# A change to a kernel

A Trainium2 kernel in raw Bass. Each change is traced through the code before it is run; then its result is given, and at the end why.

## The inputs

From the reference program:

~~~python
kernel_name = 'mk_xattn_ffn_d1_seqx_r8_09ea27'
~~~

The reference program's inputs, by name, type and shape:

~~~text
x: float32 [16, 64, 256]
ctx_2048: float32 [16, 64, 256]
L0_xattn_w: float32 [256]
L0_xattn_u: float32 [256]
L0_ffn_gate_w: float32 [256, 32]
L0_ffn_w_gate: float32 [32, 256, 96]
L0_ffn_w_up: float32 [32, 256, 96]
L0_ffn_w_down: float32 [32, 96, 256]
~~~

## The kernel

This version passes the check below. Parts that the changes do not touch are left out, as marked.

~~~python
from contextlib import ExitStack
import concourse.bass as bass
from concourse import mybir
F32 = mybir.dt.float32
F32R = mybir.dt.float32r
BF16 = mybir.dt.bfloat16
ALU = mybir.AluOpType
ACT = mybir.ActivationFunctionType
AX = mybir.AxisListType
P = 128
TOP = 8
EPS = 1e-5
LIMIT = 60.0
SEED = 2.0 ** -56
class Chain:
    def __init__(self, engine, sem):
        self.engine, self.sem, self.count, self.turn = engine, sem, 0, None
    def add(self, instruction):
        self.count += 1
        instruction.then_inc(self.sem, 1)
        return self.count if self.turn is None else self.turn * self.per_turn + self.count
    def wait(self, value):
        self.engine.wait_ge(self.sem, value)
    def link(self, instruction):
        self.wait(self.add(instruction))
    def enter(self, turn, per_turn):
        self.turn, self.per_turn, self.entered = turn, per_turn, self.count
    def leave(self, turns):
        assert self.count - self.entered == self.per_turn, (self.count - self.entered, self.per_turn)
        self.count += (turns - 1) * self.per_turn
        self.turn = None
class Unit:
    def __init__(self, n, tile, tiles, slot, norms, capped):
        self.n, self.tile, self.tiles, self.slot = n, tile, tiles, slot
        self.first_norm, self.second_norm = norms or (None, None)
        self.capped = capped
def program(nc, x, ctx_in, decay, bonus, gate_w, w_gate, w_up, w_down, out):
    NB, S, C = x.shape
    E, _, INTER = w_gate.shape
    T = NB * S
    TILES = T // P
    HALF = T // 2
    HT = TILES // 2
    KT = C // P
    BPT = P // S
    NT = 2
    SP1 = S + 1
    CAP = 2 * (T * TOP // E)
    FT = E * INTER // P
    EG = 4
    GT = EG * INTER // P
    GF = EG * INTER
    GROUPS = E // EG
    assert GT * P == GF and CAP >= HALF and KT == 2 and GROUPS % 2 == 0
    PART = KT * GF
# ... lines 56 to 62 left out
    with ExitStack() as stack:
        def sb(name, shape, dt=F32):
            return stack.enter_context(nc.sbuf_tensor(name, shape, dt))
        def sem(name):
            return stack.enter_context(nc.semaphore(name))
# ... lines 68 to 74 left out
        table_in, table_out = sb("table_in", [P, 1]), sb("table_out", [P, 1])
        neg_half = sb("neg_half", [P, HT])
        decay_sb = sb("decay_sb", [P, KT])
        bonus_sb = sb("bonus_sb", [P, KT])
# ... lines 79 to 85 left out
        gate_lo = sb("gate_lo", [P, KT, E], F32R)
        x_sb = sb("x_sb", [P, TILES, C])
        ctx_sb = sb("ctx_sb", [P, HT, C])
        ctx_tile = sb("ctx_tile", [P, 1, C])
        x1 = sb("x1", [P, TILES, C])
        h_hi = sb("h_hi", [P, KT, T], F32R)
        h_lo = sb("h_lo", [P, KT, T], F32R)
        route = sb("route", [3 * E, T], BF16)
        counts = sb("counts", [P, E])
        def sets(name, shape, dt=F32):
            return [sb(f"{name}{i}", shape(n), dt) for i, n in enumerate((NT, NT, 1))]
        PAIRS = BPT * KT
        stats, mv = sets("stats", lambda n: [P, n, 6]), sets("mv", lambda n: [P, n, 2])
        var, rstd = sets("var", lambda n: [P, n]), sets("rstd", lambda n: [P, n])
        normed = sets("normed", lambda n: [P, n, C])
        keys, values = (sets(name, lambda n: [P, n * PAIRS, SP1]) for name in ("keys", "values"))
        state = sets("state", lambda n: [P, 2, n * PAIRS, SP1])
        num, den = (sets(name, lambda n: [P, n * PAIRS, S]) for name in ("num", "den"))
        inv = [sb(f"inv{i}", [P, NT * PAIRS, S]) for i in range(2)]
        mixed = sets("mixed", lambda n: [P, KT * n * P])
        def route_sets(name, shape, dt=F32):
            return [sb(f"{name}{i}", shape(n), dt) for i, n in enumerate((HT, 1))]
        expd, replaced, rank, wts, rest = (
            route_sets(name, lambda n: [P, n, E]) for name in ("expd", "replaced", "rank", "wts", "rest"))
        top, neg_max = route_sets("top", lambda n: [P, n, TOP]), route_sets("neg_max", lambda n: [P, n])
        top_sum = route_sets("top_sum", lambda n: [P, 2, n])
        mask = route_sets("mask", lambda n: [P, n, E], BF16)
        parts = route_sets("parts", lambda n: [P, n, 3 * E], BF16)
        tile_hi = sb("tile_hi", [P, KT, P], F32R)
        tile_lo = sb("tile_lo", [P, KT, P], F32R)
# ... lines 116 to 124 left out
        bank = [stack.enter_context(nc.psum_tensor(f"bank{i}", [P, 512], F32)) for i in range(8)]
# ... lines 126 to 134 left out
        x_landed = [sem(f"x_landed{i}") for i in range(3)]
# ... lines 136 to 139 left out
        pool_chain, dve_chain, act_chain = sem("pool_chain"), sem("dve_chain"), sem("act_chain")
# ... lines 141 to 144 left out
        var_ready, rstd_ready = sem("var_ready"), sem("rstd_ready")
        k_normed, k_turned, v_turned = sem("k_normed"), sem("k_turned"), sem("v_turned")
        keys_ready, den_ready, inv_ready = sem("keys_ready"), sem("den_ready"), sem("inv_ready")
        mixed_ready, mixed_turned = sem("mixed_ready"), sem("mixed_turned")
        h_normed, h_turned, h_hi_ready, h_lo_ready = sem("h_normed"), sem("h_turned"), sem("h_hi_ready"), sem("h_lo_ready")
# ... lines 150 to 157 left out
        first_units = [Unit(n, NT * n, NT, n, (n, n + 3), False) for n in range(2)]
        LATER = HT
        def later(n):
            return Unit(n, n + 2, 1, 2, (n * 2, n * 2 + 1), True)
        early = Unit(2, HT, 1, 2, (2, 5), True)
        first_routed = Unit(0, 0, HT, 0, None, False)
        early_routed = Unit(1, HT, 1, 1, None, True)
        def later_routed(n):
            return Unit(n - 1, n + 2, 1, 1, None, True)
        ROUTED = 1 + LATER
        TURNS = GROUPS // 2
        STEPS = GROUPS * GT
        TURN_STEPS = 2 * GT
        def raw_parts(slot, part):
            r = raw[slot][:, part, :]
            if part < 2:
                return r.rearrange("p (e k i) -> p k e i", e=EG, k=KT)
            return r
        def split_view(w, slot, part):
            v = w[slot][:, part, :]
            if part < 2:
                return v.rearrange("p (k e i) -> p k e i", e=EG, k=KT)
            return v
        def up_weight(w, slot, part, k, j):
            at = k * GF + j * P
            return w[slot][:, part, at:at + P]
        def down_weight(w, slot, j, m):
            return w[slot][:, 2, j * C:(j + 1) * C].rearrange("p (c k) -> p k c", k=KT)[:, m, :]
        block = stack.enter_context(nc.Block())
        @block.sync
        def _(sp):
            sp.dma_start(x_sb[:, 0:1, :], xt[:, 0:1, :]).then_inc(x_landed[0], 16)
            sp.dma_start(x_sb[:, NT:2 * NT, :], xt[:, NT:2 * NT, :]).then_inc(x_landed[1], 16)
            sp.dma_start(ctx_sb[:, NT:2 * NT, :], ct[:, NT:2 * NT, :]).then_inc(ctx_landed[1], 16)
            sp.dma_start(x_sb[:, HT:, :], xt[:, HT:, :]).then_inc(x_landed[2], 16)
            def load(slot, group):
                experts = bass.ds(group * EG, EG)
                for part, w in ((0, wg_dram), (1, wu_dram)):
                    sp.dma_start(raw[slot][:, part, :].rearrange("p (e n) -> p e n", e=EG),
                                 w[:, experts, :]).then_inc(raw_landed[slot], 16)
                sp.dma_start(raw[slot][:, 2, :].rearrange("p (n c) -> p n c", n=GT),
                             wd_dram[:, bass.ds(group * GT, GT), :]).then_inc(raw_landed[slot], 16)
            sp.dma_start(ctx_tile[:], ct[:, HT:HT + 1, :]).then_inc(tile_landed, 16)
            load(0, 0)
            load(1, 1)
            def load_context(n):
                sp.wait_ge(v_turned, n)
                sp.dma_start(ctx_tile[:], ct[:, bass.ds(n + 2, 1), :]).then_inc(tile_landed, 16)
            def reload(half, slot, it, group):
                done = it * 6 + (half * GROUPS + slot + 1) * 3
                sp.wait_ge(w_hi_ready, done)
                sp.wait_ge(w_lo_ready, done)
                load(slot, group)
# ... lines 211 to 219 left out
            for quarter in range(4):
                sp.wait_ge(out_ready, quarter + 1)
                tiles = slice(quarter * NT, (quarter + 1) * NT)
                sp.dma_start(ot[:, tiles, :], x1[:, tiles, :]).then_inc(out_stored, 16)
            sp.wait_ge(out_stored, 64)
        @block.gpsimd
        def _(pool):
            pool.sem_inc(t_lo_ready, 1)
            chain = Chain(pool, pool_chain)
            pool.memset(ident[:], 0.0)
            pool.memset(ident_bf[:], 0.0)
            pool.memset(expert3[:], 0.0)
            pool.memset(zeros_bf[:], 0.0)
            pool.memset(ones_bf[:], 1.0)
            chain.link(pool.memset(earlier[:], 1.0))
            pool.affine_select(out=ident[:], in_=ident[:], compare_op=ALU.not_equal, fill=1.0, base=0,
                               pattern=[[-1, P]], channel_multiplier=1).then_inc(consts_ready, 1)
            pool.affine_select(out=ident_bf[:], in_=ident_bf[:], compare_op=ALU.not_equal, fill=1.0, base=0,
                               pattern=[[-1, P]], channel_multiplier=1)
            pool.affine_select(out=earlier[:], in_=earlier[:], compare_op=ALU.is_gt, fill=0.0, base=0,
                               pattern=[[1, P]], channel_multiplier=-1)
            for part in range(3):
                chain.link(pool.affine_select(out=expert3[:], in_=expert3[:], compare_op=ALU.not_equal, fill=1.0,
                                              base=-part * E, pattern=[[-1, E]], channel_multiplier=1))
            pool.memset(neg_half[:], -0.5).then_inc(consts_ready, 1)
            def split_low(slot, part, group):
                pool.wait_ge(w_hi_ready, group * 3 + part + 1)
                if not isinstance(group, int) or group >= 2:
                    pool.wait_ge(down_done, (group - 1) * GT + 2)
                pool.tensor_tensor(split_view(wlo, slot, part), raw_parts(slot, part),
                                   split_view(whi, slot, part).bitcast(F32), ALU.subtract).then_inc(w_lo_ready, 1)
            pool.wait_ge(consts_ready, 2)
            def power(u, norm):
                pool.wait_ge(var_ready, norm + 1)
                pool.tensor_tensor(rstd[u.slot][:], var[u.slot][:], neg_half[:, 0:u.tiles], ALU.pow).then_inc(rstd_ready, 1)
            def keep_low(u):
                pool.wait_ge(h_lo_ready, u.n + 1)
                pool.tensor_copy(h_lo[:, :, bass.ds(u.tile * P, P)], tile_lo[:].bitcast(F32)).then_inc(h_lo_kept, 1)
            for u in (*first_units, early):
                power(u, u.first_norm)
            for part in range(3):
                split_low(0, part, 0)
            for u in first_units:
                power(u, u.second_norm)
            power(early, early.second_norm)
            def product_low(n, k):
                pool.wait_ge(t_hi_ready, n + 2)
                pool.wait_ge(down_done, n + 1)
                pool.tensor_tensor(t_lo[k % 2][:], t_sb[:], t_hi[k % 2][:].bitcast(F32), ALU.subtract).then_inc(t_lo_ready, 1)
            def turn(half, it, front, back, final=False):
                for k in range(TURN_STEPS):
                    if not final or k < TURN_STEPS - 1:
                        product_low(it * TURN_STEPS + (half * STEPS + k), k)
                    if front and k == 0:
                        power(front, front.first_norm)
                    if front and k == 5:
                        power(front, front.second_norm)
                    ahead = k // GT + 1
                    if ahead == 1 or not final:
                        split_low(ahead % 2, k % GT, it * 2 + (half * GROUPS + ahead))
                    if back and k == 0:
                        keep_low(back)
            with pool.Fori(0, TURNS - 1) as it:
                turn(0, it, later(it + 3), later(it + 2))
            turn(0, TURNS - 1, None, later(TURNS + 1))
            with pool.Fori(0, TURNS - 1) as it:
                turn(1, it, None, None)
            turn(1, TURNS - 1, None, None, final=True)
        @block.scalar
        def _(act):
            act.dma_start(x_sb[:, 1:NT, :], xt[:, 1:NT, :]).then_inc(x_landed[0], 16)
            act.dma_start(decay_sb[:], decay.rearrange("(p k) -> p k", k=KT)).then_inc(small_landed, 16)
            act.dma_start(bonus_sb[:], bonus.rearrange("(p k) -> p k", k=KT)).then_inc(small_landed, 16)
            act.dma_start(ctx_sb[:, 0:NT, :], ct[:, 0:NT, :]).then_inc(ctx_landed[0], 16)
            act.dma_start(gate_sb[:], gate_w.rearrange("(p k) e -> p k e", k=KT)).then_inc(gate_landed, 16)
            act.sem_inc(t_hi_ready, 1)
            act.sem_inc(silu_fetched, 1)
            chain = Chain(act, act_chain)
            def decay_factors():
                act.wait_ge(small_landed, 32)
                act.wait_ge(zeroed, 1)
                for n, table in zip((NT, 1), factors):
                    for k in range(KT):
                        rows = table[:, k * n * BPT:(k + 1) * n * BPT, 1:]
                        nc.scalar.activation(rows, rows, ACT.Exp, bias=decay_sb[:, k:k + 1]).then_inc(factors_ready, 1)
                act.wait_ge(shift_ready, 1)
                nc.scalar.activation(gain[:], near[:], ACT.Exp).then_inc(factors_ready, 1)
            def exps(u):
                act.wait_ge(k_turned if u.slot < 2 else v_turned, u.n + 1)
                per, cols = u.tiles * BPT, u.tiles * P
                for k in range(KT):
                    fr = k_ps[u.slot][:, k * cols:(k + 1) * cols].rearrange("p (b s) -> p b s", s=S)
                    last = nc.scalar.activation(keys[u.slot][:, k * per:(k + 1) * per, 1:], fr, ACT.Exp,
                                                bias=shift[:, k:k + 1])
                last.then_inc(keys_ready, 1)
            def invert():
                for u in first_units:
                    act.wait_ge(den_ready, u.n + 1)
                    chain.link(nc.scalar.activation(inv[u.slot][:], den[u.slot][:], ACT.Ln))
                    nc.scalar.activation(inv[u.slot][:], inv[u.slot][:], ACT.Exp, scale=-1.0).then_inc(inv_ready, 1)
            def spread_experts():
                act.wait_ge(consts_ready, 2)
                nc.scalar.activation(spread[:], expert3[:, :, None].to_broadcast([3 * E, E, INTER]), ACT.Copy).then_inc(tables_ready, 1)
            def take_h(u):
                act.wait_ge(h_turned, u.n + 1)
                cols = u.tiles * P
                fr = h_ps[u.slot][:, 0:KT * cols].rearrange("p (k t) -> p k t", k=KT)
                if u.slot < 2:
                    at = u.tile * P
                    nc.scalar.activation(h_hi[:, :, at:at + cols], fr, ACT.Copy).then_inc(h_hi_ready, 1)
                else:
                    nc.scalar.activation(tile_hi[:], fr, ACT.Copy).then_inc(h_hi_ready, 1)
                    act.wait_ge(h_hi_ready, u.n + 1)
                    nc.scalar.activation(h_hi[:, :, bass.ds(u.tile * P, P)], tile_hi[:].bitcast(F32), ACT.Copy)
            def route_exps(u):
                act.wait_ge(max_ready, u.n + 1)
                for t in range(u.tiles):
                    last = nc.scalar.activation(expd[u.slot][:, t, :], logits_ps[u.slot][:, t * E:(t + 1) * E], ACT.Exp,
                                                bias=neg_max[u.slot][:, t:t + 1])
                last.then_inc(expd_ready, 1)
            def take_route(u):
                act.wait_ge(parts_turned, u.n + 1)
                cols = u.tiles * P
                fr = parts_ps[u.slot][0:3 * E, 0:cols]
                nc.scalar.activation(route[:, bass.ds(u.tile * P, cols)], fr, ACT.Copy).then_inc(route_ready, 1)
            def fetch_silu(n):
                act.wait_ge(silu_fetched, n + 1)
                nc.scalar.activation(table_out[:], table_in[:], ACT.Silu).then_inc(silu_fetched, 1)
            def split_high(slot, part, group):
                act.wait_ge(raw_landed[slot], group * 24 + (48 - slot * 24))
                if not isinstance(group, int) or group >= 2:
                    act.wait_ge(down_done, (group - 1) * GT + 2)
                nc.scalar.activation(split_view(whi, slot, part), raw_parts(slot, part), ACT.Copy).then_inc(w_hi_ready, 1)
            nc.scalar.preload_act_table_set("natural_log_exp_and_others")
            decay_factors()
            for u in first_units:
                exps(u)
            act.wait_ge(gate_landed, 16)
            nc.scalar.activation(gate_hi[:], gate_sb[:], ACT.Copy).then_inc(gate_hi_ready, 1)
            for part in range(3):
                split_high(0, part, 0)
            exps(early)
            invert()
            spread_experts()
            for u in first_units:
                take_h(u)
            route_exps(first_routed)
            def step(n, k, between=None):
                act.wait_ge(g_ready, n + 1)
                act.wait_ge(t1_ready, n + 1)
                nc.scalar.activation(s_sb[:], g_ps[k % 2][:], ACT.Silu).then_inc(s_ready, 1)
                if between:
                    between()
                act.wait_ge(t_ready, n + 2)
                act.wait_ge(down_done, n + 1)
                nc.scalar.activation(t_hi[k % 2][:], t_sb[:], ACT.Copy).then_inc(t_hi_ready, 1)
            def turn(half, it, front, back, routed, first_turn=False, final=False):
                def all_exps():
                    if back:
                        route_exps(routed)
                    if front:
                        exps(front)
                    fetch_silu(it * 2)
                beside = {2: all_exps}
                if first_turn:
                    beside[0] = lambda: take_route(first_routed)
                    beside[1] = lambda: take_h(back)
                if half == 0 and not first_turn:
                    fetch_silu(it * 2 - 1)
                for k in range(TURN_STEPS):
                    step(it * TURN_STEPS + (half * STEPS + k), k, beside.get(k) if half == 0 else None)
                    if back and k == 0 and not first_turn:
                        take_h(back)
                    ahead = k // GT + 1
                    if ahead == 1 or not final:
                        split_high(ahead % 2, k % GT, it * 2 + (half * GROUPS + ahead))
                    if back and k == TURN_STEPS - 1:
                        take_route(routed)
            def take_y(half):
                act.wait_ge(down_done, (half + 1) * STEPS + 2)
                if half:
                    act.wait_ge(y_turned, 2)
                for q in range(2):
                    cols = slice(q * NT * P, (q + 1) * NT * P)
                    nc.scalar.activation(y_sb[:, 0, cols], y_ps[0][:, cols], ACT.Copy).then_inc(y_copied[0], 1)
            turn(0, 0, later(3), later(2), later_routed(2), first_turn=True)
            with act.Fori(1, TURNS - 1) as it:
                turn(0, it, later(it + 3), later(it + 2), later_routed(it + 2))
            turn(0, TURNS - 1, None, later(TURNS + 1), later_routed(TURNS + 1))
            take_y(0)
            with act.Fori(0, TURNS - 1) as it:
                turn(1, it, None, None, None)
            turn(1, TURNS - 1, None, None, None, final=True)
            take_y(1)
        @block.tensor
        def _(pe):
            def turn_kv(u):
                if u is first_units[0]:
                    pe.wait_ge(consts_ready, 1)
                pe.wait_ge(k_normed, u.n + 1)
                if u.slot < 2:
                    context = ctx_sb[:, u.tile:u.tile + u.tiles, :]
                else:
                    pe.wait_ge(tile_landed, (u.n - 1) * 16)
                    if u is not early:
                        pe.wait_ge(h_normed, u.n)
                    context = ctx_tile[:]
                for to, src, turned in ((k_ps[u.slot], normed[u.slot][:], k_turned), (v_ps[u.slot], context, v_turned)):
                    if turned is v_turned and u.slot < 2:
                        pe.wait_ge(ctx_landed[u.slot], 16)
# ... lines 430 to 435 left out
            def turn_mixed(u):
                pe.wait_ge(mixed_ready, u.n + 1)
                for t in range(u.tiles):
                    for k in range(KT):
                        at = (t * KT + k) * P
                        last = nc.tensor.transpose(mixed_ps[u.slot][:, at:at + P],
                                                   mixed[u.slot][:, (k * u.tiles + t) * P:(k * u.tiles + t + 1) * P], ident[:])
                last.then_inc(mixed_turned, 1)
            def turn_h(u):
                pe.wait_ge(h_normed, u.n + 1)
                if u.slot == 2:
                    pe.wait_ge(route_ready, u.n - 1)
                for t in range(u.tiles):
                    rows = normed[u.slot][:, t, :].rearrange("p (c k) -> p k c", k=KT)
                    for k in range(KT):
                        at = (k * u.tiles + t) * P
                        last = nc.tensor.transpose(h_ps[u.slot][:, at:at + P], rows[:, k, :], ident[:])
                last.then_inc(h_turned, 1)
            def logits(u):
                if u is first_routed:
                    pe.wait_ge(gate_ready, 1)
                for t in range(u.tiles):
                    if t % NT == 0:
                        pe.wait_ge(h_hi_ready, u.n + (t // NT + 1 if u is first_routed else 2))
                        pe.wait_ge(h_lo_ready, u.n + (t // NT + 1 if u is first_routed else 2))
                    if u is first_routed:
                        cols = slice((u.tile + t) * P, (u.tile + t + 1) * P)
# ... lines 463 to 484 left out
            def turn_parts(u):
                pe.wait_ge(parts_ready, u.n + 1)
                to = parts_ps[u.slot]
                for t in range(u.tiles):
                    last = nc.tensor.transpose(to[0:3 * E, t * P:(t + 1) * P], parts[u.slot][:, t, :], ident_bf[:])
                last.then_inc(parts_turned, 1)
            def project(n, half, part, slot, j, odd, group):
# ... lines 492 to 501 left out
                for i, (w, h, k) in enumerate(terms):
                    last = nc.tensor.matmul(ps[:], up_weight(w, slot, part, k, j), h[:, k, tokens],
                                            start=(i == 0), stop=(i == len(terms) - 1))
                last.then_inc(ready, 1)
            def weights(n, half, tile):
                pe.wait_ge(t1_ready, n + 1)
                nc.tensor.matmul(w_ps[:], spread[:].rearrange("p e i -> p (e i)")[:, bass.ds(tile * P, P)],
                                 route[:, half * HALF:(half + 1) * HALF], start=True, stop=True).then_inc(w_turned, 1)
# ... lines 510 to 522 left out
            def keep_clock(count):
                for i in range(count):
                    nc.tensor.matmul(bank[7][:], zeros_bf[:, 0:P], zeros_bf[:], start=(i == 0), stop=(i == count - 1))
            def start_sums():
                for m in range(KT):
                    nc.tensor.matmul(y_ps[m][:], zeros_bf[:, 0:P], zeros_bf[:], start=True, stop=False)
            def turn_output(half):
                if half:
                    pe.wait_ge(out_ready, 2)
                for q in range(2):
                    for k in range(KT):
                        pe.wait_ge(y_copied[k], half * 2 + q + 1)
                    for t in range(NT):
                        for k in range(KT):
                            at, token = (t * KT + k) * P, (q * NT + t) * P
                            last = nc.tensor.transpose(out_ps[q][:, at:at + P], y_sb[:, k, token:token + P], ident[:])
                    last.then_inc(y_turned, 1)
            def turn(half, it, front, back, routed, first_turn=False, last_turn=False):
                for k in range(TURN_STEPS):
                    n = it * TURN_STEPS + (half * STEPS + k)
                    slot, j = k // GT, k % GT
                    final = half == 1 and last_turn and k == TURN_STEPS - 1
                    if final:
                        weights(n, half, it * TURN_STEPS + k)
                    if half or not first_turn or k:
                        project(n, half, 1, slot, j, k % 2, it * 2 + (half * GROUPS + slot))
                    if back and first_turn and k == 1:
                        project(n + 1, half, 0, 0, 2, 0, 0)
                        turn_h(back)
                    if first_turn and k == 0:
                        pe.wait_ge(route_ready, ROUTED if half else 1)
                        if half == 0:
                            pe.wait_ge(tables_ready, 1)
                    if not final:
                        weights(n, half, it * TURN_STEPS + k)
                    if front and k == 1:
                        turn_kv(front)
                    if back and k == 1:
                        logits(routed)
                    if back and k == 3:
                        ranks(routed)
                    if front and k == 5:
                        turn_mixed(front)
                    if back and k == 5:
                        turn_parts(routed)
                    if half == 0 and first_turn and k == 0:
                        keep_clock(5)
                    elif half == 0 and first_turn and k == 1:
                        pass
                    elif k < TURN_STEPS - 1 or not last_turn:
                        project(n + 1, half, 0, (k + 1) // GT % 2, (k + 1) % GT, (k + 1) % 2,
                                it * 2 + (half * GROUPS + (k + 1) // GT))
                    elif half == 0:
                        pe.wait_ge(h_lo_kept, LATER)
                        project(n + 1, 1, 0, 0, 0, 0, GROUPS)
                    if k > 0:
                        down(n - 1, (k - 1) // GT, (k - 1) % GT, (k - 1) % 2, it * 2 + (half * GROUPS + (k - 1) // GT))
                    elif not first_turn:
                        down(n - 1, 1, GT - 1, 1, None)
                    else:
                        if half:
                            turn_output(0)
                        start_sums()
                    if back and k == 0 and not first_turn:
                        turn_h(back)
# ... lines 588 to 613 left out
            with pe.Fori(1, TURNS - 1) as it:
                turn(1, it, None, None, None)
            turn(1, TURNS - 1, None, None, None, last_turn=True)
            down(2 * STEPS - 1, 1, GT - 1, 1, None, last_step=True)
            turn_output(1)
        @block.vector
        def _(dve):
            dve.sem_inc(t1_ready, 1)
            dve.sem_inc(t_ready, 1)
            chain = Chain(dve, dve_chain)
            link = chain.link
            for table in factors:
                last = nc.vector.memset(table[:], 0.0)
# ... lines 627 to 629 left out
            nc.vector.memset(counts[:], 0.0)
            link(nc.vector.memset(table_in[:], 0.0))
            def settle():
                dve.sem_inc(settled, 1)
            def link_settled(instruction):
                chain.link(instruction)
                settle()
            def norm_stats(src, *units):
                for u in units:
                    for t in range(u.tiles):
                        last = nc.vector.bn_stats(stats[u.slot][:, t, :], src[:, u.tile + t, :])
                link_settled(last)
                for u in units:
                    for t in range(u.tiles):
                        last = nc.vector.bn_aggr(mv[u.slot][:, t, :], stats[u.slot][:, t, :])
                link(last)
                for u in units:
                    nc.vector.tensor_scalar(var[u.slot][:], mv[u.slot][:, :, 1], EPS, None, ALU.add).then_inc(var_ready, 1)
            def norm_apply(u, src, ready, norm):
                dve.wait_ge(rstd_ready, norm + 1)
                for t in range(u.tiles):
                    last = nc.vector.tensor_scalar(normed[u.slot][:, t, :], src[:, u.tile + t, :], mv[u.slot][:, t, 0:1],
                                                   rstd[u.slot][:, t:t + 1], ALU.subtract, ALU.mult)
                last.then_inc(ready, 1)
            def stats_x(u):
                dve.wait_ge(x_landed[u.slot], 32 if u.slot == 0 else 16)
                norm_stats(x_sb, u)
            def norm_x(u):
                norm_apply(u, x_sb, k_normed, u.first_norm)
            def bonus_parts():
                dve.wait_ge(small_landed, 32)
                nc.vector.tensor_scalar(near[:], bonus_sb[:], LIMIT, -LIMIT, ALU.min, ALU.max)
                link(nc.vector.tensor_scalar(shrink[:], bonus_sb[:], -1.0, 0.0, ALU.mult, ALU.min))
                nc.vector.tensor_scalar(shift[:], shrink[:], -LIMIT, None, ALU.max).then_inc(shift_ready, 1)
            def flat(a):
                return a.rearrange("p b s -> p (b s)")
            def recur(u):
                s, per = u.slot, u.tiles * BPT
                by_decay = flat(factors[0 if s < 2 else 1][:])
                dve.wait_ge(keys_ready, u.n + 1)
                dve.wait_ge(v_turned, u.n + 1)
                v = v_ps[s][:, 0:KT * u.tiles * P].rearrange("p (b s) -> p b s", s=S)
                nc.vector.tensor_scalar(values[s][:, :, 0:1], v[:, :, 0:1], SEED, None, ALU.mult)
                weighed = chain.add(nc.vector.tensor_tensor(values[s][:, :, 1:], keys[s][:, :, 1:], v, ALU.mult))
                dve.wait_ge(factors_ready, 2 * KT + 1)
                q_done = chain.add(nc.vector.tensor_tensor_scan(flat(state[s][:, 1]), by_decay, flat(keys[s][:]), 0.0, ALU.mult, ALU.add))
                chain.wait(weighed)
                p_done = chain.add(nc.vector.tensor_tensor_scan(flat(state[s][:, 0]), by_decay, flat(values[s][:]), 0.0, ALU.mult, ALU.add))
                for to, now, before, done in ((den, keys, state[s][:, 1], q_done), (num, values, state[s][:, 0], p_done)):
                    chain.wait(done)
                    for k in range(KT):
                        rows = slice(k * per, (k + 1) * per)
                        last = nc.vector.scalar_tensor_tensor(out=to[s][:, rows, :], in0=now[s][:, rows, 1:], scalar=gain[:, k:k + 1],
                                                              in1=before[:, rows, 0:S], op0=ALU.mult, op1=ALU.add)
                    if to is den and s < 2:
                        last.then_inc(den_ready, 1)
                    else:
                        done = chain.add(last)
                return done
            def invert(u, done):
                chain.wait(done)
                link(nc.vector.reciprocal(den[u.slot][:], den[u.slot][:]))
            def recur_and_invert(u):
                invert(u, recur(u))
            def mix(u):
                s = u.slot
                if s < 2:
                    y = keys[s][:, :, 1:]
                    dve.wait_ge(inv_ready, u.n + 1)
                    link(nc.vector.tensor_tensor(y, den[s][:], inv[s][:], ALU.mult))
                    link(nc.vector.scalar_tensor_tensor(out=den[s][:], in0=y, scalar=2.0, in1=inv[s][:],
                                                        op0=ALU.subtract, op1=ALU.mult))
                nc.vector.tensor_tensor(mixed[s][:].rearrange("p (b s) -> p b s", s=S), num[s][:], den[s][:],
                                        ALU.mult).then_inc(mixed_ready, 1)
            def add_mixed(*units):
                for u in units:
                    dve.wait_ge(mixed_turned, u.n + 1)
                    for t in range(u.tiles):
                        y = mixed_ps[u.slot][:, t * C:(t + 1) * C].rearrange("p (k c) -> p c k", k=KT)
                        last = nc.vector.tensor_tensor(x1[:, u.tile + t, :].rearrange("p (c k) -> p c k", k=KT),
                                                       x_sb[:, u.tile + t, :].rearrange("p (c k) -> p c k", k=KT), y,
                                                       ALU.subtract if u.slot < 2 else ALU.add)
                link_settled(last)
                norm_stats(x1, *units)
            def norm_h(u):
                norm_apply(u, x1, h_normed, u.second_norm)
            def h_low(u):
                dve.wait_ge(h_hi_ready, u.n + 1)
                cols = slice(u.tile * P, (u.tile + u.tiles) * P) if u.slot < 2 else None
                fr = h_ps[u.slot][:, 0:KT * u.tiles * P].rearrange("p (k t) -> p k t", k=KT)
                hi, lo = (h_hi[:, :, cols], h_lo[:, :, cols]) if u.slot < 2 else (tile_hi[:], tile_lo[:])
                nc.vector.tensor_tensor(lo, fr, hi.bitcast(F32), ALU.subtract).then_inc(h_lo_ready, 1)
            def largest(u):
                dve.wait_ge(logits_ready, u.n + 1)
                n = slice(0, u.tiles)
                lg = logits_ps[u.slot][:, 0:u.tiles * E].rearrange("p (n e) -> p n e", e=E)
                nc.vector.tensor_reduce(neg_max[u.slot][:, n], lg, AX.X, ALU.max, negate=True).then_inc(max_ready, 1)
            def choose(u):
# ... lines 728 to 733 left out
                for t in range(u.tiles):
                    nc.vector.match_replace(out=replaced[u.slot][:, t, :], in_to_replace=top[u.slot][:, t, :],
                                            in_values=expd[u.slot][:, t, :], imm_value=-1.0)
                link(nc.vector.reduce_sum(top_sum[u.slot][:, 0, n], top[u.slot][:, n, :], AX.X))
                nc.vector.reciprocal(top_sum[u.slot][:, 1, n], top_sum[u.slot][:, 0, n])
                nc.vector.tensor_scalar(mask[u.slot][:, n, :], replaced[u.slot][:, n, :], 0.0, None, ALU.is_lt).then_inc(mask_ready, 1)
                dve.wait_ge(mask_ready, u.n + 1)
                for t in range(u.tiles):
                    last = nc.vector.scalar_tensor_tensor(out=wts[u.slot][:, t, :], in0=expd[u.slot][:, t, :],
                                                          scalar=top_sum[u.slot][:, 1, t:t + 1], in1=mask[u.slot][:, t, :],
                                                          op0=ALU.mult, op1=ALU.mult)
                link(last)
            def weigh(u):
                s, n = u.slot, slice(0, u.tiles)
                def count():
                    dve.wait_ge(ranks_ready, u.n + 1)
                    link(nc.vector.tensor_tensor(counts[:], counts[:], ranks_ps[s][:, u.tiles * E:(u.tiles + 1) * E], ALU.add))
                if u.capped:
                    dve.wait_ge(ranks_ready, u.n + 1)
                    for t in range(u.tiles):
                        last = nc.vector.tensor_tensor(rank[s][:, t, :], ranks_ps[s][:, t * E:(t + 1) * E], counts[:], ALU.add)
                    link(last)
                    link(nc.vector.scalar_tensor_tensor(out=wts[s][:, n, :], in0=rank[s][:, n, :], scalar=float(CAP),
                                                        in1=wts[s][:, n, :], op0=ALU.is_lt, op1=ALU.mult))
                    count()
                part = [parts[s][:, n, i * E:(i + 1) * E] for i in range(3)]
                first = chain.add(nc.vector.tensor_copy(part[0], wts[s][:, n, :]))
                if not u.capped:
                    count()
                chain.wait(first)
                link(nc.vector.tensor_tensor(rest[s][:, n, :], wts[s][:, n, :], part[0], ALU.subtract))
                link(nc.vector.tensor_copy(part[1], rest[s][:, n, :]))
                nc.vector.tensor_tensor(part[2], rest[s][:, n, :], part[1], ALU.subtract).then_inc(parts_ready, 1)
            for u in first_units:
                stats_x(u)
            bonus_parts()
            for u in first_units:
                norm_x(u)
            stats_x(early)
            recur(first_units[0])
            norm_x(early)
            recur(first_units[1])
            for u in first_units:
                mix(u)
            add_mixed(*first_units)
            in_hand = recur(early)
            for u in first_units:
                norm_h(u)
            dve.wait_ge(gate_hi_ready, 1)
            nc.vector.tensor_tensor(gate_lo[:], gate_sb[:], gate_hi[:].bitcast(F32), ALU.subtract).then_inc(gate_ready, 1)
            invert(early, in_hand)
            for u in first_units:
                h_low(u)
            mix(early)
            largest(first_routed)
            choose(first_routed)
            weigh(first_routed)
            def step(n, k):
                dve.wait_ge(w_turned, n + 1)
                dve.wait_ge(s_ready, n + 1)
                dve.wait_ge(t_ready, n + 1)
                nc.vector.tensor_tensor(t1_sb[:], w_ps[:], s_sb[:], ALU.mult).then_inc(t1_ready, 1)
                dve.wait_ge(t1_ready, n + 2)
                dve.wait_ge(u_ready, n + 1)
                dve.wait_ge(t_hi_ready, n + 1)
                dve.wait_ge(t_lo_ready, n + 1)
                nc.vector.tensor_tensor(t_sb[:], u_ps[:], t1_sb[:], ALU.mult).then_inc(t_ready, 1)
            def turn(half, it, front, back, routed, first_turn=False):
                beside = {0: [(stats_x, front), (h_low, back), (norm_x, front)],
                          1: [(largest, routed)], 2: [(choose, routed)], 3: [(recur_and_invert, front)],
                          4: [(mix, front), (weigh, routed)], 5: [(add_mixed, front), (norm_h, front)]}
                if first_turn:
                    beside[0] = [(add_mixed, early), (norm_h, early)] + beside[0]
                for k in range(TURN_STEPS):
                    step(it * TURN_STEPS + (half * STEPS + k), k)
                    for stage, u in beside.get(k, []):
                        if u:
                            stage(u)
            LINKS = 20
            def take_y(half):
                dve.wait_ge(down_done, (half + 1) * STEPS + 2)
                if half:
                    dve.wait_ge(y_turned, 2)
                for q in range(2):
                    cols = slice(q * NT * P, (q + 1) * NT * P)
                    nc.vector.tensor_copy(y_sb[:, 1, cols], y_ps[1][:, cols]).then_inc(y_copied[1], 1)
            def add_output(half):
                for q in range(2):
                    dve.wait_ge(y_turned, half * 2 + q + 1)
                    for t in range(NT):
                        y = out_ps[q][:, t * C:(t + 1) * C].rearrange("p (k c) -> p c k", k=KT)
                        rows = x1[:, half * HT + q * NT + t, :].rearrange("p (c k) -> p c k", k=KT)
                        last = nc.vector.tensor_tensor(rows, rows, y, ALU.add)
                    last.then_inc(out_ready, 1)
            turn(0, 0, later(3), later(2), later_routed(2), first_turn=True)
            with dve.Fori(0, TURNS - 2) as again:
                chain.enter(again, LINKS)
                turn(0, again + 1, later(again + 4), later(again + 3), later_routed(again + 3))
            chain.leave(TURNS - 2)
            turn(0, TURNS - 1, None, later(TURNS + 1), later_routed(TURNS + 1))
            take_y(0)
            turn(1, 0, None, None, None)
# ... lines 836 to 840 left out
            dve.wait_ge(down_done, 2 * STEPS)
            nc.vector.tensor_tensor(t_lo[1][:], t_sb[:], t_hi[1][:].bitcast(F32), ALU.subtract).then_inc(t_lo_ready, 1)
            take_y(1)
            add_output(1)
_INS = ['x', 'ctx_2048', 'L0_xattn_w', 'L0_xattn_u', 'L0_ffn_gate_w', 'L0_ffn_w_gate', 'L0_ffn_w_up', 'L0_ffn_w_down']
_OUTS = [((16, 64, 256), 'float32')]
def kernel(**inputs):
# ... lines 848 to 853 left out
    for name in _INS:
        a = _np.ascontiguousarray(inputs[name])
        arrays[f"in_{name}_dram"] = a
        args.append(nc.dram_tensor(f"in_{name}_dram", a.shape, _mybir.dt.from_np(a.dtype), kind="ExternalInput").ap())
    for i, (shape, dtype) in enumerate(_OUTS):
        dt = _mybir.dt.from_np(_np.dtype(dtype))
        args.append(nc.dram_tensor(f"out_{i}_dram", shape, dt, kind="ExternalOutput").ap())
# ... lines 861 to 865 left out
~~~

## The check

Each version is built for the chip and then run in the instruction-level simulator with its race detector on. The run must end, and the outputs must be finite and agree with the reference within bounds. A version can fail by a data race, a semaphore race, a deadlock, NaN or inf, wrong values, a read of memory that it has not written, or a refusal by the build. The simulator fills memory that was never written with NaN and refuses most reads of bytes that still belong to an earlier tile.

## Change 1, to the kernel above

~~~diff
--- before.py
+++ after.py
@@ -97,6 +97,7 @@
         PAIRS = BPT * KT
         stats, mv = sets("stats", lambda n: [P, n, 6]), sets("mv", lambda n: [P, n, 2])
         var, rstd = sets("var", lambda n: [P, n]), sets("rstd", lambda n: [P, n])
+        neg_mean, offset = sets("neg_mean", lambda n: [P, n]), sets("offset", lambda n: [P, n])
         normed = sets("normed", lambda n: [P, n, C])
         keys, values = (sets(name, lambda n: [P, n * PAIRS, SP1]) for name in ("keys", "values"))
         state = sets("state", lambda n: [P, 2, n * PAIRS, SP1])
@@ -251,7 +252,13 @@
             pool.wait_ge(consts_ready, 2)
             def power(u, norm):
                 pool.wait_ge(var_ready, norm + 1)
-                pool.tensor_tensor(rstd[u.slot][:], var[u.slot][:], neg_half[:, 0:u.tiles], ALU.pow).then_inc(rstd_ready, 1)
+                if u.slot == 2 and u is not early:
+                    if norm is u.first_norm:
+                        pool.wait_ge(h_normed, u.n)
+                    else:
+                        pool.wait_ge(k_normed, u.n + 1)
+                chain.link(pool.tensor_tensor(rstd[u.slot][:], var[u.slot][:], neg_half[:, 0:u.tiles], ALU.pow))
+                pool.tensor_tensor(offset[u.slot][:], neg_mean[u.slot][:], rstd[u.slot][:], ALU.mult).then_inc(rstd_ready, 1)
             def keep_low(u):
                 pool.wait_ge(h_lo_ready, u.n + 1)
                 pool.tensor_copy(h_lo[:, :, bass.ds(u.tile * P, P)], tile_lo[:].bitcast(F32)).then_inc(h_lo_kept, 1)
@@ -312,6 +319,18 @@
                     last = nc.scalar.activation(keys[u.slot][:, k * per:(k + 1) * per, 1:], fr, ACT.Exp,
                                                 bias=shift[:, k:k + 1])
                 last.then_inc(keys_ready, 1)
+            def norm_apply(u, src, ready, norm):
+                act.wait_ge(rstd_ready, norm + 1)
+                for t in range(u.tiles):
+                    tile = u.tile + t
+                    last = nc.scalar.activation(normed[u.slot][:, t, :], src[:, bass.ds(tile, 1), :] if u.slot == 2 else src[:, tile, :],
+                                                ACT.Identity, bias=offset[u.slot][:, t:t + 1], scale=rstd[u.slot][:, t:t + 1])
+                last.then_inc(ready, 1)
+            def norm_x(u):
+                act.wait_ge(x_landed[u.slot], 32 if u.slot == 0 else 16)
+                norm_apply(u, x_sb, k_normed, u.first_norm)
+            def norm_h(u):
+                norm_apply(u, x1, h_normed, u.second_norm)
             def invert():
                 for u in first_units:
                     act.wait_ge(den_ready, u.n + 1)
@@ -353,7 +372,10 @@
             nc.scalar.preload_act_table_set("natural_log_exp_and_others")
             decay_factors()
             for u in first_units:
+                norm_x(u)
+            for u in first_units:
                 exps(u)
+            norm_x(early)
             act.wait_ge(gate_landed, 16)
             nc.scalar.activation(gate_hi[:], gate_sb[:], ACT.Copy).then_inc(gate_hi_ready, 1)
             for part in range(3):
@@ -361,6 +383,8 @@
             exps(early)
             invert()
             spread_experts()
+            for u in first_units:
+                norm_h(u)
             for u in first_units:
                 take_h(u)
             route_exps(first_routed)
@@ -382,7 +406,7 @@
                     fetch_silu(it * 2)
                 beside = {2: all_exps}
                 if first_turn:
-                    beside[0] = lambda: take_route(first_routed)
+                    beside[0] = lambda: (take_route(first_routed), norm_h(early))
                     beside[1] = lambda: take_h(back)
                 if half == 0 and not first_turn:
                     fetch_silu(it * 2 - 1)
@@ -393,6 +417,10 @@
                     ahead = k // GT + 1
                     if ahead == 1 or not final:
                         split_high(ahead % 2, k % GT, it * 2 + (half * GROUPS + ahead))
+                    if front and k == (1 if first_turn else 0):
+                        norm_x(front)
+                    if front and k == TURN_STEPS - 1:
+                        norm_h(front)
                     if back and k == TURN_STEPS - 1:
                         take_route(routed)
             def take_y(half):
@@ -644,18 +672,11 @@
                         last = nc.vector.bn_aggr(mv[u.slot][:, t, :], stats[u.slot][:, t, :])
                 link(last)
                 for u in units:
+                    nc.vector.tensor_scalar(neg_mean[u.slot][:], mv[u.slot][:, :, 0], -1.0, None, ALU.mult)
                     nc.vector.tensor_scalar(var[u.slot][:], mv[u.slot][:, :, 1], EPS, None, ALU.add).then_inc(var_ready, 1)
-            def norm_apply(u, src, ready, norm):
-                dve.wait_ge(rstd_ready, norm + 1)
-                for t in range(u.tiles):
-                    last = nc.vector.tensor_scalar(normed[u.slot][:, t, :], src[:, u.tile + t, :], mv[u.slot][:, t, 0:1],
-                                                   rstd[u.slot][:, t:t + 1], ALU.subtract, ALU.mult)
-                last.then_inc(ready, 1)
             def stats_x(u):
                 dve.wait_ge(x_landed[u.slot], 32 if u.slot == 0 else 16)
                 norm_stats(x_sb, u)
-            def norm_x(u):
-                norm_apply(u, x_sb, k_normed, u.first_norm)
             def bonus_parts():
                 dve.wait_ge(small_landed, 32)
                 nc.vector.tensor_scalar(near[:], bonus_sb[:], LIMIT, -LIMIT, ALU.min, ALU.max)
@@ -711,8 +732,6 @@
                                                        ALU.subtract if u.slot < 2 else ALU.add)
                 link_settled(last)
                 norm_stats(x1, *units)
-            def norm_h(u):
-                norm_apply(u, x1, h_normed, u.second_norm)
             def h_low(u):
                 dve.wait_ge(h_hi_ready, u.n + 1)
                 cols = slice(u.tile * P, (u.tile + u.tiles) * P) if u.slot < 2 else None
@@ -767,18 +786,13 @@
             for u in first_units:
                 stats_x(u)
             bonus_parts()
-            for u in first_units:
-                norm_x(u)
             stats_x(early)
             recur(first_units[0])
-            norm_x(early)
             recur(first_units[1])
             for u in first_units:
                 mix(u)
             add_mixed(*first_units)
             in_hand = recur(early)
-            for u in first_units:
-                norm_h(u)
             dve.wait_ge(gate_hi_ready, 1)
             nc.vector.tensor_tensor(gate_lo[:], gate_sb[:], gate_hi[:].bitcast(F32), ALU.subtract).then_inc(gate_ready, 1)
             invert(early, in_hand)
@@ -799,11 +813,11 @@
                 dve.wait_ge(t_lo_ready, n + 1)
                 nc.vector.tensor_tensor(t_sb[:], u_ps[:], t1_sb[:], ALU.mult).then_inc(t_ready, 1)
             def turn(half, it, front, back, routed, first_turn=False):
-                beside = {0: [(stats_x, front), (h_low, back), (norm_x, front)],
+                beside = {0: [(stats_x, front), (h_low, back)],
                           1: [(largest, routed)], 2: [(choose, routed)], 3: [(recur_and_invert, front)],
-                          4: [(mix, front), (weigh, routed)], 5: [(add_mixed, front), (norm_h, front)]}
+                          4: [(mix, front), (weigh, routed)], 5: [(add_mixed, front)]}
                 if first_turn:
-                    beside[0] = [(add_mixed, early), (norm_h, early)] + beside[0]
+                    beside[0] = [(add_mixed, early)] + beside[0]
                 for k in range(TURN_STEPS):
                     step(it * TURN_STEPS + (half * STEPS + k), k)
                     for stage, u in beside.get(k, []):
~~~

### Trace

1. The hunks, in order.
 - New SBUF `neg_mean` and `offset`, three slots of `[P, n]` each (n = 2, 2, 1).
 - Pool `power`: new waits on `h_normed`/`k_normed` for later units; the `pow` becomes `chain.link(...)`; a second op writes `offset` and carries the `rstd_ready` increment.
 - Scalar gains `norm_apply`, `norm_x`, `norm_h`: they read `x_sb`/`x1`, `offset`, `rstd`, write `normed`, and increment `k_normed`/`h_normed`.
 - Scalar prologue: `norm_x(first_units)`, `norm_x(early)`, `norm_h(first_units)`.
 - Scalar first turn: `norm_h(early)` joins `beside[0]`. Every turn with a front: `norm_x` at k = 0 or 1, `norm_h` at k = 5.
 - Vector `norm_stats` also writes `neg_mean`; Vector's `norm_apply`, `norm_x`, `norm_h` and their calls go.

2. Sizes. `x` is (16, 64, 256), so T = 1024, TILES = 8, HT = 4. The last later unit is `later(TURNS + 1)`, on tile TURNS+3 = 7, so TURNS = 4 and GROUPS = 8. `split_high(ahead % 2, k % GT, ...)` uses `k % GT` as one of three parts, so GT = 3 and TURN_STEPS = 6. Pool's first loop `Fori(0, TURNS - 1)` makes three trips, with fronts later(3), later(4), later(5). The new data is 40 bytes per partition, which needs no sum.

3. Vector chain count. Is `LINKS = 20` still right? The removed `norm_apply` had no link, and `neg_mean` adds none. `leave` asserts an unchanged count, so this closes.

4. `neg_mean`. It reads `mv` after `link(last)` on `bn_aggr`. The next op on the same queue, `var`, carries `var_ready`; the Trainium skill's VectorE page states that the next op does not start until the pipe empties, so `neg_mean` is finished by then unless the second op is not held, and ScalarE/VectorE queues are strict FIFO. Pool waits `var_ready >= norm + 1` and reads both. Overwriting: the second statistics of a slot follow `mixed_turned`, which follows `keys_ready`, `k_turned`, `k_normed` and `rstd_ready`, and the last is incremented by the op that read `neg_mean`. For the following unit, can `stats_x(front)` at k = 0 overwrite `neg_mean[2]` before Pool's second-norm product of the previous unit? Vector's step 0 of that turn does not name `rstd_ready`. Its `s_ready` wait comes from Scalar's step after `norm_h` at k = 5 of the earlier turn, which waited `rstd_ready`. Closed. In the first turn, `add_mixed(early)` then `stats_x(later(3))` both write slot 2, with Pool's read for `early` second norm between them and no Vector wait on `rstd_ready` left in that stretch. The removed `norm_h(early)` held that wait. This one is left open: `beside[0]` is now `add_mixed(early)`, `stats_x(front)`, `h_low(back)`.

5. Following that. `add_mixed(early)` writes `neg_mean[2]` and `var[2]` and gives `var_ready` = 6. Pool then does `pow` and the product. Vector goes straight to `stats_x(front)`: `bn_stats` link, `bn_aggr` link, then `neg_mean[2]` and `var[2]` again. `x_landed[2]` was met long ago. Nothing printed makes the second write wait for Pool's read, so this is a write-after-read race on `neg_mean[2]` and `var[2]`. Later turns are covered by step 4.

6. New Pool pair. The product reads `rstd[u.slot]`, which the preceding Pool op writes, and only `chain.link` orders the two. `add` returns `self.count if self.turn is None`; Pool never calls `enter`. Counts before the loop: one memset link and three `affine_select` links make 4. Powers for norms 0, 1, 2 use 5, 6, 7, and norms 3, 4, 5 use 8, 9, 10. The loop body is traced once, so its two links wait for the constants 11 and 12.

7. Running it. Trip 0: the first `pow` increments `pool_chain` to 11 and waits 11; the second goes to 12 and waits 12. Both hold. Trip 1: `pool_chain` is already 12, so `wait_ge(pool_chain, 11)` passes before the new `pow` (increment 13) has finished. The product then reads `rstd[2]` with nothing ordering it after the write. Trip 2 repeats this with increments 15 and 16. Is there another wait between the two ops? None is printed. The Trainium skill's GPSIMD page says completion gates only what waits on the semaphore and does not hold back the next Pool instruction. Each core does keep to its own 16 partitions, but that page gives no completion order between the two ops that would stand in for the wait. No order covers this read-after-write on `rstd[2]`.

8. The new Pool waits. `norm is u.first_norm` compares the same object passed by the caller, so the branch is right. later(3): `h_normed >= 3` comes from `norm_h(early)` on Scalar, and the second power waits `k_normed >= 4`. They keep `rstd`/`offset` from being overwritten while Scalar reads them.

9. Deadlock in the first turn. Scalar step 0 gives `s_ready`, then `take_route` gives `route_ready` = 1, so PE does `weights(0)` and Vector finishes step 0, runs `add_mixed(early)`, and Pool gives `rstd_ready` = 6 before its own turn. `norm_h(early)` then passes. PE's `turn_h` at k = 1 gives `h_turned`, which Scalar's step 1 takes. `norm_x(later(3))` after step 1 needs `rstd_ready` 7, issued by Pool at k = 0 ahead of `keep_low`. PE's `turn_kv` then sees `k_normed` = 4. No cycle. `down` is partly left out, but PE calls no `down` before that `turn_kv`.

10. Middle turn. `take_h(back)` waits `h_turned` before `norm_x(front)` overwrites `normed[2]`. At k = 5 Pool's second power follows `product_low`, and `norm_h` follows Scalar's `split_high`. `x1` is written before `var_ready`. No cycle and no stale `normed`.

11. Operands. `activation` with `[P, 1]` scale and bias in SBUF is what the ScalarE page allows, and cheap functions such as copy and identity sit in every table set. The `bass.ds(tile, 1)` source has an extra size-1 dim against a `[P, C]` output; the element counts agree, and the printed code does not show whether the builder minds.

12. Weighing. The certain fault is step 7: on trips 1 and 2 the product reads `rstd[2]` behind a wait that earlier increments already met. Step 5 is a second unordered pair, on `neg_mean[2]`/`var[2]`, and it lies earlier in the run. Both are accesses to SBUF that nothing orders, with finite values either way. A semaphore-race report for the stale wait is a lesser possibility. The forecast is a data race.

Verdict before the run: it fails with a data race (chance of passing: 5 in 100).

### Result

The version failed with a data race.

~~~text
RaceCondition: Single-core race (core 0)
WRITE(var2) without proper synchronization with prior op READ(var2) which is Pool instruction #32, but this WRITE is only synchronized with Pool instructions through #31.
Prior Instruction I-256 :  PL TensorTensor wait:S[var_ready]>=6 out=[dt.float32@rstd2_set:[[1, 128], [1, 1]]] in=[dt.float32@var2_set:[[1, 128], [1, 1]], dt.float32@neg_half_set:[[4, 128], [1, 1]]] op=AluOpType.pow  update:S[pool_chain]++1
Current Instruction I-2592 : DVE TensorScalarPtr out=[dt.float32@var2_set:[[1, 128], [1, 1]]] in=[dt.float32@mv2_set+1:[[2, 128], [2, 1]], 0.00001] op0=AluOpType.add reverse0=False op1=AluOpType.bypass reverse1=False apply_transpose=False is_tensor_scalar_addr=False is_scalar_tensor_tensor=False is_tensor_tensor_scan=False negate_second_output=False  update:S[var_ready]++1
~~~

## Trying a fix

Step 5 found this: Pool #32 is the `pow` for `early`'s second norm; I-2592 is `stats_x(later(3))` rewriting `var2`. Vector needs `rstd_ready` 6 first. Step 7's stale `pool_chain` waits need mending too; the removed `h_low(back)` before `k_normed` order is put back in case it guards shared PSUM.

~~~diff
--- before.py
+++ after.py
@@ -288,5 +288,7 @@
                         keep_low(back)
             with pool.Fori(0, TURNS - 1) as it:
+                chain.enter(it, 2)
                 turn(0, it, later(it + 3), later(it + 2))
+            chain.leave(TURNS - 1)
             turn(0, TURNS - 1, None, later(TURNS + 1))
             with pool.Fori(0, TURNS - 1) as it:
@@ -329,4 +331,6 @@
             def norm_x(u):
                 act.wait_ge(x_landed[u.slot], 32 if u.slot == 0 else 16)
+                if u.slot == 2 and u is not early:
+                    act.wait_ge(h_lo_ready, u.n)
                 norm_apply(u, x_sb, k_normed, u.first_norm)
             def norm_h(u):
@@ -677,4 +681,6 @@
             def stats_x(u):
                 dve.wait_ge(x_landed[u.slot], 32 if u.slot == 0 else 16)
+                if u.slot == 2 and u is not early:
+                    dve.wait_ge(rstd_ready, u.first_norm)
                 norm_stats(x_sb, u)
             def bonus_parts():
~~~

For `later(3)` the new wait asks for `rstd_ready` 6, which Pool gives after both reads and before its turn loop. Pool's two links now wait for 11 and 12 plus twice the trip. Scalar's `h_lo_ready` wait follows its own `take_h(back)`, so Vector can meet it. No cycle appears among the printed waits. The left-out PSUM layout and Tensor lines could still hide an order that the removed Vector calls supplied, which is the main risk. Chance of passing: 80 in 100.

The patched version passed the check.

The run confirms that the race on `var2` is cured; the patched version was not run on a chip. No run tested a hunk alone. The patch adds more order than needed: the `rstd_ready` wait also holds back `bn_stats` and `bn_aggr`, which touch nothing Pool reads. The `h_lo_ready` wait rests on a guess at the left-out PSUM layout, and no run shows that it is needed. No other printed place calls for mending.

## Why change 1 failed

The deciding rule: a write to a reused buffer must be ordered after its last reader on another engine, by a wait of its own or through a chain of other waits. Before the change, `norm_h(early)` on Vector held that wait between `add_mixed(early)` and `stats_x(front)`. The Trainium skill's architecture page says that engines run in parallel and meet only through semaphores, so a chip could also compute `rstd[2]` from the wrong variance.

The trace in hindsight. The forecast of a data race was right. Step 5 decided it.

Step 12 ranks wrongly: "The certain fault is step 7". The pair reported is step 5's, which is met earlier.

Step 4 says "`neg_mean` is finished by then" from the pipe drain; the VectorE page calls that drain "not a data-visibility fence". The reason is weak, but the passed run reports no race on `neg_mean`.

Step 7's counts hold: trip 1 enters with `pool_chain` at 12 and the wait after its `pow` asks for 11. The check stopped before that wait, so the run does not show whether it is a fault; "certain" in step 12 was too strong for that reason too. The patched version lacks the stale wait: `chain.enter(it, 2)` makes the waits 13 and 14 on trip 1, 15 and 16 on trip 2, and `chain.leave(TURNS - 1)` takes the count from 12 to 16.

Steps 9 and 10 find no cycle although lines of `project` and `turn_kv` are left out.

To carry over. When work moves to another engine, list the waits that leave with it and find every later access on the old engine that they ordered after another engine's access to the same bytes. When a linked instruction enters a hardware loop, recompute its wait value for the second trip.
